# A change to a kernel

A Trainium2 kernel in raw Bass. Each change is traced through the code before it is run; then its result is given, and at the end why.

## The inputs

From the reference program:

~~~python
kernel_name = 'mk_xattn_ffn_d2_seqx_r4_43a457'
~~~

The reference program's inputs, by name, type and shape:

~~~text
x: float32 [16, 256, 256]
ctx_1024: float32 [16, 256, 256]
L0_xattn_igate_w: float32 [8, 768]
L0_xattn_igate_b: float32 [8]
L0_xattn_fgate_w: float32 [8, 768]
L0_xattn_fgate_b: float32 [8]
L0_xattn_ln_scale: float32 [256]
L0_ffn_gate_w: float32 [16, 256]
L0_ffn_Wg: float32 [16, 512, 256]
L0_ffn_Wu: float32 [16, 512, 256]
L0_ffn_Wd: float32 [16, 256, 512]
L0_ffn_Ws_g: float32 [512, 256]
L0_ffn_Ws_u: float32 [512, 256]
L0_ffn_Ws_d: float32 [256, 512]
L1_ffn_Wg: float32 [256, 8]
L1_ffn_bg: float32 [8]
L1_ffn_W1: float32 [8, 256, 1024]
L1_ffn_b1: float32 [8, 1024]
L1_ffn_W2: float32 [8, 1024, 256]
L1_ffn_b2: float32 [8, 256]
L1_ffn_gamma: float32 [256]
L1_ffn_beta: float32 [256]
~~~

## The kernel

This version passes the check below. Parts that the changes do not touch are left out, as marked.

~~~python
import numpy as np
import concourse.bass as bass
from concourse import mybir
from contextlib import ExitStack
FP = mybir.dt.float32
BF = mybir.dt.bfloat16
U32 = mybir.dt.uint32
I32 = mybir.dt.int32
FR = mybir.dt.float32r
ALU = mybir.AluOpType
ACT = mybir.ActivationFunctionType
AX = mybir.AxisListType
B, S, D, NH = 16, 256, 256, 8
# ... lines 14 to 17 left out
TS = 256
TILES = (2 * N + E1 * (TS - 1)) // TS
EPS = 1e-5
REG = N + TS
R32 = float(np.sqrt(32.0))
SLROWS = (E1 * REG + TS + 1023) // 1024 * 1024
# ... lines 24 to 30 left out
    def of(self, *key):
        if not self.end:
            return self.sem, 1
        return self.sem, self.at[key]
    def all(self):
        return self.sem, self.end or 1
class Bank:
    def __init__(self, t):
        self.t, self.until = t, None
    def take(self, sig, *key):
        was, self.until = self.until, (sig, key)
        return was[0].of(*was[1]) if was else None
class Turns:
    def __init__(self, banks):
        self.banks, self.i, self.got = banks, -1, {}
    def take(self, use, sig, *key):
        self.i = (self.i + 1) % len(self.banks)
        bank = self.banks[self.i]
        self.got[use] = bank.t
        return bank.t, bank.take(sig, *key)
    def of(self, *use):
        return self.got.get(use, self.banks[0].t)
# ... lines 53 to 59 left out
def build(nc, A, out):
    ctx = ExitStack()
    with ctx:
# ... lines 63 to 74 left out
        dZ = dram("dZ", [N + TS, D])
        dSL = dram("dSL", [SLROWS, 16])
        dOUT = dram("dOUT", [N + TS, D])
        quad = ctx.enter_context(nc.psum_tensor("quad", [128, 4, 512], FP))
        banks = [Bank(quad[:, i, :]) for i in range(4)]
        banks += [Bank(ctx.enter_context(nc.psum_tensor(f"pb{i}", [128, 512], FP))) for i in range(4, 8)]
# ... lines 81 to 184 left out
        def pe_stage1(pe):
            pe.wait_ge(*const_g.of("stri"))
            def q_transposed(b):
                bank, was = misc.take(("q", b), a_prep, "qT", b)
# ... lines 189 to 196 left out
            def gates(g):
                bank, was = misc.take(("gate", g), v_prep, "rows", g)
# ... lines 199 to 213 left out
            def gate_cols(g):
                pe.wait_ge(*a_prep.of("wf", g))
                srcs = [r_a[:, 0:128], r_a[:, 128:256], r_ee[:, 0:128], r_ee[:, 128:256], r_wf[:, 0:128], r_wf[:, 128:256]]
                for i0, i1 in ((0, 4), (4, 6)):
                    bank, was = misc.take(("cols", g, i0), a_prep, "cols", g, i0)
# ... lines 219 to 254 left out
            def h_transposed(b):
                bank, was = misc.take(("H", b), v_tail, b, "Hl")
# ... lines 257 to 264 left out
            def router(b):
                bank, was = misc.take(("lg", b), a_tail, "lg", b)
# ... lines 267 to 280 left out
            def up(p, f, m):
                if p or f:
                    pe.wait_ge(*(a_ffn.of("gelu", *prev(p, f)) if m == 0 else v_ffn.of("gf", *prev(p, f))))
# ... lines 284 to 294 left out
            def down(p, tt):
                bank, was = misc.take(("dn", p, tt), v_ffn, "ys", p, tt)
# ... lines 297 to 307 left out
            def scores_transposed(r):
                bank, was = misc.take(("sc", r), a_rt, "sc", r)
# ... lines 310 to 315 left out
            def picks_transposed(r):
                bank, was = misc.take(("ix", r), v_rt, "idx", r)
# ... lines 318 to 402 left out
        def dve_stage1(v):
# ... lines 404 to 527 left out
            def gate_up(p, f):
                v.wait_ge(*a_ffn.of("gelu", p, f))
# ... lines 530 to 693 left out
        def act_stage1(a):
# ... lines 695 to 699 left out
            def forget_log(g):
# ... lines 701 to 703 left out
                a.activation(r_l[:, :], r_l[:, :], ACT.Ln, bias=ones[:, 0:1]).then_inc(*a_prep.up("ln", g))
            def forget_exp(g):
                a.wait_ge(*v_prep.of("t", g))
                a.activation(r_ee[:, :], r_t[:, :], ACT.Exp, scale=-1.0)
                a.activation(r_wf[:, 0:128], r_a[:, 0:128], ACT.Exp, bias=r_nM[:, 127:128])
                a.activation(r_wf[:, 128:256], r_nM[:, 128:256], ACT.Exp, bias=r_M[:, 127:128]).then_inc(*a_prep.up("wf", g))
            def cols_copy(g):
# ... lines 711 to 717 left out
                a.activation(cols[g % 2][:, 2:4, :], bank[:, 256:512].rearrange("p (i t) -> p i t", i=2), ACT.Identity,
                             scale=R32, bias=epsc[:, 0:1]).then_inc(*a_prep.up("cols", g, 0))
# ... lines 720 to 729 left out
            def decay(b, c):
# ... lines 731 to 738 left out
                for h in range(NH):
                    col = 32 * (b % 4) + h
                    ins = a.activation(Dm[b % 2][:, c, h, :], MB[b % 2][:, h, 128 * c:128 * c + 128], ACT.Exp,
                                       bias=cols[b // 4 % 2][:, c, col:col + 1])
# ... lines 743 to 759 left out
            def gelu(p, f):
# ... lines 761 to 763 left out
                a.activation(gs[f % 2][:, :], banks[4].t[:, :], ACT.Gelu).then_inc(*a_ffn.up("gelu", p, f))
# ... lines 765 to 778 left out
            for s in STEPS1:
# ... lines 780 to 783 left out
                if s % 2 == 0:
                    if p is not None:
                        h_round(p, 0)
                        gelu(p, 1)
# ... lines 788 to 795 left out
                    if p is not None:
                        gelu(p, 2)
# ... lines 798 to 803 left out
                    if p is not None:
                        gelu(p, 3)
# ... lines 806 to 813 left out
                    if p1 is not None:
                        gelu(p1, 0)
# ... lines 816 to 1045 left out
        def pe_stage2(pe):
            def x_transposed(x, bp):
                bank, was = tb_ex.take((x, bp), v_ex, "xl", x, bp)
# ... lines 1049 to 1054 left out
            def up(x, f, m):
                bank = banks[2 * m + f % 2]
                was = bank.take(*((a_ex, "gelu", x, f) if m == 0 else (v_ex, "gf", x, f)))
# ... lines 1058 to 1070 left out
            def down(x, tt):
                bank, was = yb_ex.take((x, tt), a_ex, "y", x, tt)
# ... lines 1073 to 1096 left out
        def dve_stage2(v):
# ... lines 1098 to 1106 left out
            def gate_up(x, f):
                v.wait_ge(*a_ex.of("gelu", x, f))
# ... lines 1109 to 1119 left out
            for x in range(E0):
# ... lines 1121 to 1130 left out
                if x == 3:
                    v.wait_ge(*sl_g.of("rows"))
                    v.tensor_scalar(sli[:, :], sli[:, :], TS - 1, None, ALU.bitwise_and).then_inc(*v_sl.up("in tile"))
                    v.wait_ge(*v_sl.of("in tile"))
                    v.tensor_scalar(slz[:, :, 1:2].bitcast(I32), sli[:, :].unsqueeze(2), N, None, ALU.add).then_inc(*v_sl.up("empty"))
        def act_stage2(a):
# ... lines 1137 to 1148 left out
            def gelu(x, f):
# ... lines 1150 to 1152 left out
                a.activation(eg[f % 2][:, :], banks[f % 2].t[:, :], ACT.Gelu).then_inc(*a_ex.up("gelu", x, f))
# ... lines 1154 to 1168 left out
            for x in range(E0 + 1):
                for f in range(4):
                    if x < E0:
                        gelu(x, f)
# ... lines 1173 to 1235 left out
        FULL, PARTS = 2 * N // TS, E1 - 1
# ... lines 1237 to 1250 left out
        before = M4.ring("before", 2, [128, 8, 5])
# ... lines 1252 to 1302 left out
        def pe_stage3(pe):
            def own_scores(b):
                bank, was = sb3.take((b,), v_l1, "S", b)
# ... lines 1306 to 1315 left out
            def attend(b):
                bank, was = qb3.take((b,), v_l1, "x3", b)
# ... lines 1318 to 1321 left out
                s, q_ = S3[b % 6], Q3[b // 2 % 2][:, chunks(b), :]
                pe.matmul(bank[:, 0:256], s[:, 0, :], q_[:, 0, :], start=True, stop=True)
                pe.matmul(bank[:, 256:512], s[:, 1, :], q_[:, 0, :], start=True, stop=False)
                pe.matmul(bank[:, 256:512], s[:, 2, :], q_[:, 1, :], start=False, stop=True).then_inc(*pe_l1.up("Q", b))
            def z_transposed(b):
                bank, was = tb3.take((b,), a_l1, "zT", b)
# ... lines 1328 to 1336 left out
            def logits(j):
                was = banks[6].take(v_l1, "l", j)
# ... lines 1339 to 1348 left out
            def places(j):
                was = banks[7].take(v_r3, j, "place")
# ... lines 1351 to 1376 left out
            was = banks[6].take(v_r3, "cnt")
            pe.wait_ge(*was)
            pe.matmul(banks[6].t[:, 0:8], ones[:, 0:128], before[(PAIRS - 1) % 2][:, :, 4], start=True, stop=True).then_inc(*pe_l1.up("n"))
        def dve_stage3(v):
# ... lines 1381 to 1462 left out
                v.tensor_tensor_scan(flat5(before[p % 2]), flat5(carry), flat5(firsts[p % 2]), 0.0, ALU.mult, ALU.add).then_inc(*v_r3.up(p, "before"))
# ... lines 1464 to 1493 left out
            v.tensor_scalar(t256[:, :], ti[:, :], float(TS), None, ALU.mult).then_inc(*v_r3.up("tables"))
# ... lines 1495 to 1542 left out
            v.scalar_tensor_tensor(out=hi[:, :, :], in0=per_row(t256), scalar=float(TS), in1=per_expert(1), op0=ALU.add, op1=ALU.min).then_inc(*v_r3.up("hi"))
# ... lines 1544 to 1569 left out
            v.tensor_scalar(key[:, :, :], val[:, :, :], float(TS // 2), 0.0, ALU.add, ALU.min).then_inc(*v_r3.up("back"))
# ... lines 1571 to 1593 left out
        def act_stage3(a):
            a.dma_start(w1r[:, :, :], A["L1g"].rearrange("(k p) e -> p k e", p=128)).then_inc(*r3_ld.up("w", by=16))
            a.dma_start(bgr[:, :], to_all(A["bg"], E1)).then_inc(*r3_ld.up("b", by=16))
            def normed(dst, kind, key, b):
                j = b // 2
                a.wait_ge(*v_l1.of(*(("zb", j) if kind == 0 else ("xb", j) if j < 4 else ("zb", j - 2))))
                for c in range(2 * (b % 2), 2 * (b % 2) + 2):
                    ins = a.activation(dst[:, c, :], x2[j % 4][:, c, :], ACT.Identity, scale=sm3[j % 2][:, kind, c, 8:9],
                                       bias=sm3[j % 2][:, kind, c, 10:11])
# ... lines 1603 to 1609 left out
            def add_q(b):
# ... lines 1611 to 1613 left out
                for c in range(2 * (b % 2), 2 * (b % 2) + 2):
                    ins = a.activation(x[:, c, :], x[:, c, :], ACT.Identity, scale=s[:, c, 11:12], bias=s[:, c, 10:11])
# ... lines 1616 to 1634 left out
            for i in STEPS:
# ... lines 1636 to 1649 left out
                if i == 2:
                    a.wait_ge(*c3_g.of("zer"))
                    for d_ in (dOUT, dZ):
                        a.dma_start(by_chunk(d_[N:N + TS, :]), zer[:, :, :]).then_inc(*pad_st.up("zer", by=16))
# ... lines 1654 to 1700 left out
            ctxT_in(0)
            ctxT_in(1)
            for s in sc_st:
                sp.wait_ge(*s.all())
            x_in(0)
            x_in(1)
            ctxT_in(2)
            x_in(2)
            ctxT_in(3)
            x_in(3)
            ctxT_in(4)
            for i in STEPS:
                if at(i) is not None:
                    sp.wait_ge(*v_l1.of("x3", 2 * i + 1))
                    sp.dma_start(by_chunk(out[pair_rows(i), :]), x2[i % 4][:, :, :]).then_inc(*x3_st[i % 4].up(i, by=16))
                    if i and at(i + 4) is not None:
                        ctxT_in(i + 4)
                    sp.wait_ge(*a_l1.of("z", 2 * i + 1))
                    for d_ in (dZ, dOUT):
                        sp.dma_start(by_chunk(d_[pair_rows(i), :]), z3[i % 3][:, :, :]).then_inc(*z_st[i % 3].up(i, by=16))
                if at(i + 4) is not None:
                    x_in(i + 4)
            for s in (*x3_st, *z_st):
                sp.wait_ge(*s.all())
        M4.st.close()
        M7 = Mem()
        w2r = M7.ring("w2r", 3, [128, 2048])
        w1p = M7.ring("w1p", 2, [128, 2, H1])
        xf = M7.ring("xf", 2, [128, 2, TS // 2])
        xs = M7.ring("xs", 3, [128, 2, D])
        es = M7.ring("es", 6, [128, 2, 2])
        b1c = M7.ring("b1c", 6, [128, 8])
        b2c = M7.ring("b2c", 4, [128, D])
        wh = M7.ring("wh", 3, [128, 1024], FR)
        hh = M7.ring("hh", 2, [128, 4, TS], FR)
        hl = M7.ring("hl", 2, [128, 4, TS], FR)
        xh = M7.ring("xh", 2, [128, 2, TS], FR)
        xl = M7.ring("xl", 2, [128, 2, TS], FR)
        gl = M7.ring("gl", 3, [128, 2, TS])
        wl = M7.ring("wl", 3, [128, 1024], FR)
        y1 = M7.ring("y1", 2, [128, 2, D])
        w1f = W1[:, :, :, :].rearrange("p x k f -> p (x k) f")
        es_ld, b1_ld = ring("tile_loaded", 6), ring("tile_b1_loaded", 6)
        gz_ld = ring("tile_x_gathered", 3)
        b2_ld = ring("tile_b2_loaded", 4)
        w2_ld = ring("tile_w2_loaded", 3)
        w1p_ld = ring("part_w1_loaded", 2)
        sy_st = sig("tile_y_added")
        pe_t, v_t, a_t = sig("pe_tile"), sig("dve_tile"), sig("act_tile")
        ab4 = in_turn(banks[1:4])
        UNITS = []
        for i in range(VISITS):
            UNITS.append((i, 1, 0))
            if i:
                UNITS.append((i - 1, 2, 1))
            UNITS += [(i, 1, 1), (i, 2, 0)]
        UNITS.append((VISITS - 1, 2, 1))
        UNIT = {u: n for n, u in enumerate(UNITS)}
        def hidden(i, half):
            return (2 * i + half) % 2
        def width(i):
            return TS if ORDER[i] < FULL else TS // 2
        def blocks(i):
            return range(width(i) // 128)
        def whole(i):
            return width(i) < TS
        def remainder(i):
            return ORDER[i] - FULL
        def pe_stage4(pe):
            def x_transposed(i):
                was = banks[0].take(a_t, "xh", i) if whole(i) else banks[0].take(v_t, "xl", i)
                if was:
                    pe.wait_ge(*was)
                pe.wait_ge(*gz_ld[i % 3].of(i))
                tv = banks[0].t[:, :].rearrange("p (k t) -> p k t", k=2)
                for k in range(2):
                    for c in blocks(i):
                        ins = pe.transpose(tv[:, k, 128 * c:128 * c + 128], xs[i % 3][:, c, 128 * k:128 * k + 128], ident[:, :])
                ins.then_inc(*pe_t.up("x", i))
            def up(i, half):
# ... lines 1781 to 1789 stand in the diff
                            pe.wait_ge(*a_t.of("xh", i))
                    elif q_ == 0:
                        pe.wait_ge(*v_t.of("w", n))
                        if half == 0:
                            pe.wait_ge(*v_t.of("xl", i))
                    for c in range(2):
# ... lines 1796 to 1802 stand in the diff
                        for ww, xx in ((vh, xh), (vh, xl), (vl, xh)):
                            for k in range(2):
                                ins = pe.matmul(bank[:, TS * c:TS * c + width(i)], ww[:, k, fs], xx[i % 2][:, k, 0:width(i)], start=m == 0, stop=m == 5)
                                m += 1
                    ins.then_inc(*pe_t.up("up", i, half, q_))
            def down(i, half):
                n = UNIT[i, 2, half]
                s = hidden(i, half)
                for tt in blocks(i):
                    bank = banks[4 + 2 * (i % 2) + tt]
                    if half == 0:
                        was = bank.take(v_t, "y", i, tt)
                        if was:
                            pe.wait_ge(*was)
                    if tt == 0:
                        pe.wait_ge(*v_t.of("w", n))
                        pe.wait_ge(*v_t.of("hl", i, half, 1))
                    m = 0
                    for c in range(4):
                        for a_, b_ in ((hh, wh), (hh, wl), (hl, wh)):
                            ins = pe.matmul(bank.t[:, 0:256], a_[s][:, c, 128 * tt:128 * tt + 128], b_[n % 3][:, 256 * c:256 * c + 256],
                                            start=half == 0 and m == 0, stop=half == 1 and m == 11)
                            m += 1
                ins.then_inc(*pe_t.up("dn", i, half))
            x_transposed(0)
            for i, kind, half in UNITS:
                if kind == 1:
                    up(i, half)
                    if half == 0 and i + 1 < VISITS:
                        x_transposed(i + 1)
                else:
                    down(i, half)
        def freed(n):
            i, kind, half = UNITS[n]
            return ("up", i, half, 1) if kind == 1 else ("dn", i, half)
        def w1_src(r, half):
            return w1f[:, bass.ds(r * 2, 2), 512 * half:512 * half + 512]
        def w2_src(i, half):
            return w2r[i % 3][:, 1024 * half:1024 * half + 1024]
        def w_dst(t, kind):
            return t[:, :].rearrange("p (k f) -> p k f", k=2) if kind == 1 else t[:, :]
        def dve_stage4(v):
            regs = {}
            def expert(i):
                if i not in regs:
                    regs[i] = v.value_load(te[0:1, 0, ORDER[i]:ORDER[i] + 1], min_val=0, max_val=E1 - 1)
                    regs.pop(i - 2, None)
                return regs[i]
            def w_low(n):
                i, kind, half = UNITS[n]
                if whole(i) and kind == 1:
                    return
                if n >= 3:
                    v.wait_ge(*pe_t.of(*freed(n - 3)))
                src = w1_src(expert(i), half) if kind == 1 else w2_src(i, half)
                if (kind, half) == (2, 1):
                    v.wait_ge(*w2_ld[i % 3].of(i))
                    v.tensor_copy(w_dst(wh[n % 3], kind), src).then_inc(*v_t.up("wh", n))
                    v.wait_ge(*v_t.of("wh", n))
                else:
                    v.wait_ge(*a_t.of("w", n))
                v.tensor_tensor(w_dst(wl[n % 3], kind), src, w_dst(wh[n % 3], kind), ALU.subtract).then_inc(*v_t.up("w", n))
            def x_low(i):
                if whole(i):
                    return
                v.wait_ge(*a_t.of("xh", i))
                v.tensor_tensor(xl[i % 2][:, :, :], banks[0].t[:, :].rearrange("p (k t) -> p k t", k=2), xh[i % 2][:, :, :],
                                ALU.subtract).then_inc(*v_t.up("xl", i))
            w_low(0)
            w_low(1)
            x_low(0)
            for n, (i, kind, half) in enumerate(UNITS):
                if n + 2 < len(UNITS):
                    w_low(n + 2)
                if kind == 1:
                    for q_ in range(2):
                        v.wait_ge(*a_t.of("hh", i, half, q_))
                        w = slice(0, width(i))
                        v.tensor_tensor(hl[hidden(i, half)][:, 2 * q_:2 * q_ + 2, w], gl[(2 * (2 * i + half) + q_) % 3][:, :, w],
                                        hh[hidden(i, half)][:, 2 * q_:2 * q_ + 2, w], ALU.subtract).then_inc(*v_t.up("hl", i, half, q_))
                    if half == 0 and i + 1 < VISITS:
                        x_low(i + 1)
                elif half == 1:
                    v.wait_ge(*pe_t.of("dn", i, 1))
                    v.wait_ge(*b2_ld[i % 4].of(i))
                    if i >= 2:
                        v.wait_ge(*sy_st.of(i - 2))
                    for tt in blocks(i):
                        v.tensor_tensor(y1[i % 2][:, tt, :], banks[4 + 2 * (i % 2) + tt].t[:, 0:256], b2c[i % 4][:, :], ALU.add).then_inc(*v_t.up("y", i, tt))
                    tt = blocks(i)[-1]
                    v.wait_ge(*v_t.of("y", i, tt))
                    v.tensor_scalar(y1[i % 2][:, tt, :], y1[i % 2][:, tt, :], es[i % 6][:, tt, 0:1], None, ALU.mult).then_inc(*v_t.up("yw", i))
        def act_stage4(a):
            regs = {}
            def expert(i):
                if i not in regs:
                    if i == FIRST:
                        a.wait_ge(*v_r3.of("part tiles"))
                    regs[i] = a.value_load(te[0:1, 0, ORDER[i]:ORDER[i] + 1], min_val=0, max_val=E1 - 1)
                    regs.pop(i - 2, None)
                return regs[i]
            def w_high(n):
                i, kind, half = UNITS[n]
                if (kind, half) != (2, 1) and not (whole(i) and kind == 1):
                    if n >= 3:
                        a.wait_ge(*pe_t.of(*freed(n - 3)))
                    if kind == 2:
                        a.wait_ge(*w2_ld[i % 3].of(i))
                    src = w1_src(expert(i), half) if kind == 1 else w2_src(i, half)
                    a.copy(w_dst(wh[n % 3], kind), src).then_inc(*a_t.up("w", n))
            def x_high(i):
                a.wait_ge(*pe_t.of("x", i))
                if whole(i):
                    if remainder(i) >= 2:
                        a.wait_ge(*pe_t.of("up", ORDER.index(ORDER[i] - 2), 1, 1))
                    a.copy(xf[remainder(i) % 2][:, :, :], banks[0].t[:, :].rearrange("p (k t) -> p k t", k=2)[:, :, 0:width(i)]).then_inc(*a_t.up("xh", i))
                    return
                if i >= 2:
                    a.wait_ge(*pe_t.of("up", i - 2, 1, 1))
                a.copy(xh[i % 2][:, :, :], banks[0].t[:, :].rearrange("p (k t) -> p k t", k=2)).then_inc(*a_t.up("xh", i))
            for s in (w1_ld, pad_st, *x3_st, *z_st):
                a.wait_ge(*s.all())
            a.wait_ge(*v_r3.of("full tiles"))
            w_high(0)
            w_high(1)
            x_high(0)
            for n, (i, kind, half) in enumerate(UNITS):
                if n + 2 < len(UNITS):
                    w_high(n + 2)
                if kind == 1:
# ... lines 1933 to 1939 stand in the diff
                            j = m - 3
# ... lines 1941 to 1947 stand in the diff
                            a.wait_ge(*pe_t.of("dn", i - 1, half))
                        a.copy(hh[hidden(i, half)][:, 2 * q_:2 * q_ + 2, 0:width(i)], g_[:, :, 0:width(i)]).then_inc(*a_t.up("hh", i, half, q_))
                    if half == 0 and i + 1 < VISITS:
                        x_high(i + 1)
                elif half == 1 and width(i) == TS:
                    a.wait_ge(*v_t.of("y", i, 0))
                    a.activation(y1[i % 2][:, 0, :], y1[i % 2][:, 0, :], ACT.Copy, scale=es[i % 6][:, 0, 0:1]).then_inc(*a_t.up("yw", i))
        def pool_stage4(g):
            def gather(i):
                if i >= 3:
                    g.wait_ge(*pe_t.of("x", i - 3))
                g.wait_ge(*es_ld[i % 6].of(i))
                for c in blocks(i):
                    g.indirect_dma_start(out=xs[i % 3][:, c, :], out_offset=None, in_=dZ[:, :],
                                         in_offset=bass.IndirectOffsetOnAxis(ap=es[i % 6][:, c, 1:2].bitcast(U32), axis=0)
                                         ).then_inc(*gz_ld[i % 3].up(i, by=16))
            g.wait_ge(*pad_st.all())
            for i in range(3):
                gather(i)
            for i in range(VISITS):
                if i + 3 < VISITS:
                    gather(i + 3)
                if i == 4:
                    g.wait_ge(*ln_ld.all())
                if 0 <= i - 4 < B:
                    g.dma_start(by_chunk(out[rows(i - 4), :]), bet[:, :].unsqueeze(1).to_broadcast([128, 2, D]), accum_op=ALU.add
                                ).then_inc(*beta_st.up(i - 4, by=16))
                for tt in reversed(blocks(i)):
                    g.wait_ge(*(v_t if tt == blocks(i)[-1] else a_t).of("yw", i))
                    if i and tt == blocks(i)[-1]:
                        g.wait_ge(*sy_st.of(i - 1))
                    g.indirect_dma_start(out=dOUT[:, :], out_offset=bass.IndirectOffsetOnAxis(ap=es[i % 6][:, tt, 1:2].bitcast(U32), axis=0),
                                         in_=y1[i % 2][:, tt, :], in_offset=None, compute_op=ALU.add).then_inc(*sy_st.up(i, by=16))
            g.wait_ge(*sy_st.all())
            g.wait_ge(*beta_st.all())
        def sp_stage4(sp):
            def entries(i):
                if i >= 6:
                    sp.wait_ge(*sy_st.of(i - 6))
                if i == FIRST:
                    sp.wait_ge(*v_r3.of("part tiles"))
                r = sp.value_load(te[0:1, 1, ORDER[i]:ORDER[i] + 1], min_val=0, max_val=E1 * REG)
                sp.dma_start(es[i % 6][:, 0:len(blocks(i)), :], dSL[bass.ds(r, width(i)), 0:2].rearrange("(c p) d -> p c d", p=128)).then_inc(*es_ld[i % 6].up(i, by=16))
            def biases(i):
                r = sp.value_load(te[0:1, 0, ORDER[i]:ORDER[i] + 1], min_val=0, max_val=E1 - 1)
                if i >= 6:
                    sp.wait_ge(*a_t.of("gelu", i - 6, 1, 1))
                sp.dma_start(b1c[i % 6][:, :], A["b1"][bass.ds(r, 1), :, :].rearrange("a p c -> (a p) c")).then_inc(*b1_ld[i % 6].up(i, by=16))
                if i >= 4:
                    sp.wait_ge(*v_t.of("y", i - 4, blocks(i - 4)[-1]))
                sp.dma_start(b2c[i % 4][:, :], A["b2"][bass.ds(r, 1), :].to_broadcast([128, D])).then_inc(*b2_ld[i % 4].up(i, by=16))
            def second_w(i):
                r = sp.value_load(te[0:1, 0, ORDER[i]:ORDER[i] + 1], min_val=0, max_val=E1 - 1)
                if i >= 3:
                    sp.wait_ge(*v_t.of("w", UNIT[i - 3, 2, 1]))
                sp.dma_start(w2r[i % 3][:, :], A["W2"][bass.ds(r, 1), :, :].rearrange("a p c -> (a p) c")).then_inc(*w2_ld[i % 3].up(i, by=16))
            def first_w(i):
                j = remainder(i)
                r = sp.value_load(te[0:1, 0, ORDER[i]:ORDER[i] + 1], min_val=0, max_val=E1 - 1)
                if j >= 2:
                    sp.wait_ge(*pe_t.of("up", ORDER.index(ORDER[i] - 2), 1, 1))
                sp.dma_start(w1p[j % 2][:, :, :], A["W1"][bass.ds(r, 1), :, :].rearrange("a (k p) f -> p (a k) f", p=128)
                             ).then_inc(*w1p_ld[j % 2].up(j, by=16))
            sp.wait_ge(*sx_st.all())
            sp.wait_ge(*v_r3.of("full tiles"))
            for i in range(VISITS + 3):
                if i >= 3:
                    second_w(i - 3)
                    if whole(i - 3):
                        first_w(i - 3)
                if i < VISITS:
                    entries(i)
                if 2 <= i < VISITS + 2:
                    biases(i - 2)
                if i == 5:
                    sp.dma_start(gam[:, :], to_all(A["gamma"], D)).then_inc(*ln_ld.up("g", by=16))
                    sp.dma_start(bet[:, :], to_all(A["beta"], D)).then_inc(*ln_ld.up("b", by=16))
        M7.st.close()
        M8 = Mem()
        fsm = M8.ring("fsm", PAIRS, [128, 4, 16])
# ... lines 2028 to 2083 left out
        def act_stage5(a):
# ... lines 2085 to 2090 left out
            def squares(j):
                a.wait_ge(*v_f.of("m", j))
                for c in range(4):
                    ins = a.activation(banks[c].t[:, 0:256], zc[j][:, c, :], ACT.Square, bias=fsm[j][:, c, 11:12], accum_out=fsm[j][:, c, 13:14])
                ins.then_inc(*a_f.up("squares", j))
            for j in range(PAIRS):
                s = fsm[j]
                a.wait_ge(*v_f.of("b", j))
                for c in range(4):
# ... lines 2100 to 2102 left out
                    ins = a.activation(nc_[j % 4][:, c, :], zc[j][:, c, :], ACT.Identity, scale=s[:, c, 8:9], bias=s[:, c, 10:11])
# ... lines 2104 to 2197 left out
~~~

## The check

Each version is built for the chip and then run in the instruction-level simulator with its race detector on. The run must end, and the outputs must be finite and agree with the reference within bounds. A version can fail by a data race, a semaphore race, a deadlock, NaN or inf, wrong values, a read of memory that it has not written, or a refusal by the build. The simulator fills memory that was never written with NaN and refuses most reads of bytes that still belong to an earlier tile. The race detector takes semaphore waits and drains, with what follows from them, as order. Queue order serves between TensorE's matmuls and transposes, except in the row-tile case below; on another engine it does not order a compute instruction's write after an earlier compute instruction's read, whatever the distance. It also counts as data races, when nothing orders them, two engines on one PSUM bank and 32-partition quadrant, reads included; two matmuls from different row tiles of one tiling mode into one bank and quadrant; and two Pool instructions in which different Q7 cores both read or both write the same 16 partitions, the cores being counted from each operand's start partition. A wait on an engine's compute instruction covers its earlier compute instructions. Most reads of SBUF or PSUM bytes last written under another tensor's name are refused, padding included.

## Change 1, to the kernel above

~~~diff
--- before.py
+++ after.py
@@ -1781,9 +1781,10 @@
                 n = UNIT[i, 1, half]
                 vh, vl = (t[n % 3][:, :].rearrange("p (k f) -> p k f", k=2) for t in (wh, wl))
                 for q_ in range(2):
-                    bank, was = ab4.take((i, half, q_), a_t, "gelu", i, half, q_)
-                    if was:
-                        pe.wait_ge(*was)
+                    if q_ == 0 or not whole(i):
+                        bank, was = ab4.take((i, half, q_), a_t, "gelu", i, half, 1 if whole(i) else q_)
+                        if was:
+                            pe.wait_ge(*was)
                     if q_ == 0 and whole(i):
                         if half == 0:
                             pe.wait_ge(*w1p_ld[remainder(i) % 2].of(remainder(i)))
@@ -1796,7 +1797,7 @@
                         fs = slice(128 * (2 * q_ + c), 128 * (2 * q_ + c) + 128)
                         if whole(i):
                             for k in range(2):
-                                ins = pe.matmul(bank[:, TS * c:TS * c + width(i)], w1p[remainder(i) % 2][:, k, 512 * half:512 * half + 512][:, fs],
+                                ins = pe.matmul(bank[:, fs], w1p[remainder(i) % 2][:, k, 512 * half:512 * half + 512][:, fs],
                                                 xf[remainder(i) % 2][:, k, :], start=k == 0, stop=k == 1)
                             continue
                         m = 0
@@ -1933,7 +1934,7 @@
                     for q_ in range(2):
                         m = 2 * (2 * i + half) + q_
                         g_ = gl[m % 3]
-                        a.wait_ge(*pe_t.of("up", i, half, q_))
+                        a.wait_ge(*pe_t.of("up", i, half, 1 if whole(i) else q_))
                         if q_ == 0 and half == 0:
                             a.wait_ge(*b1_ld[i % 6].of(i))
                         if m >= 3:
@@ -1941,7 +1942,9 @@
                             a.wait_ge(*v_t.of("hl", j // 4, j // 2 % 2, j % 2))
                         for c in range(2):
                             cc = 4 * half + 2 * q_ + c
-                            ins = a.activation(g_[:, c, 0:width(i)], ab4.of(i, half, q_)[:, TS * c:TS * c + width(i)], ACT.Gelu, bias=b1c[i % 6][:, cc:cc + 1])
+                            c0 = 2 * q_ + c
+                            pre = ab4.of(i, half, 0)[:, 128 * c0:128 * c0 + 128] if whole(i) else ab4.of(i, half, q_)[:, TS * c:TS * c + TS]
+                            ins = a.activation(g_[:, c, 0:width(i)], pre, ACT.Gelu, bias=b1c[i % 6][:, cc:cc + 1])
                         ins.then_inc(*a_t.up("gelu", i, half, q_))
                         a.wait_ge(*a_t.of("gelu", i, half, q_))
                         if q_ == 0 and i:
~~~

### Trace

1. The hunks, in order.
- Hunk 1, `pe_stage4.up`: for `whole(i)` visits, one `ab4` bank (`banks[1:4]`) is taken per half, at `q_ == 0`, and released on `a_t` `("gelu", i, half, 1)`. Full visits still take one bank per `q_`.
- Hunk 2: the whole-visit matmul output moves from `bank[:, TS*c:TS*c+width(i)]` to `bank[:, fs]`.
- Hunk 3, `act_stage4`: for whole visits both `q_` wait on `pe_t` `("up", i, half, 1)`.
- Hunk 4: the Gelu input becomes `pre`, taken from `ab4.of(i, half, 0)[:, 128*c0:128*c0+128]` for whole visits and `ab4.of(i, half, q_)[:, TS*c:TS*c+TS]` for full ones.

2. Shapes and columns. `whole(i)` means `width(i) = TS // 2 = 128`. `fs = slice(128*(2*q_+c), ...+128)` gives these columns:
- (q_, c) = (0,0): 0:128
- (0,1): 128:256
- (1,0): 256:384
- (1,1): 384:512

The bank is [128, 512] fp32, so 512 columns fill it exactly and nothing crosses into the next bank. `xf[...][:, k, :]` has 128 columns, matching the output width. ScalarE uses `c0 = 2*q_ + c`, the same four ranges, and writes `g_[:, c, 0:128]`. For full visits `width(i) = TS`, so `TS*c:TS*c+TS` equals the old slice. `cc = 4*half + 2*q_ + c` is unchanged and still pairs bias column with weight chunk `512*half + fs`.

3. Is `bank` defined at `q_ == 1` on a whole visit? It is a local of `up`, set in trip `q_ == 0` of the same call and kept. `ab4.got` receives key `(i, half, 0)` only, and ScalarE asks `ab4.of(i, half, 0)` for whole visits, so the fallback `self.banks[0].t` is not what gets read once the key is recorded. Full visits record and read `(i, half, 0)` and `(i, half, 1)`.

4. Do four groups in one bank spoil each other? Each group is `start=k == 0, stop=k == 1`, two matmuls back to back. The Trainium skill, PSUM — Partial Sum Buffer, states that a `first_mm` matmul clears the written-bits of the whole bank, not the data, and warns about two groups open at once. Run by hand:
- (0,0): k=0 clears the bits and writes 0:128; k=1 adds.
- (0,1): k=0 clears the bits and writes 128:256; 0:128 keeps its finished data; k=1 adds onto bits just set.
- (1,0) and (1,1) go the same way.

Matmuls complete in program order, as that page states, so each group is closed before the next `start`. All matmuls use 128 contraction rows, so there is a single row tile.

5. Does ScalarE read the bank while TensorE still writes its other half? This is the hazard that packing creates: Gelu of `q_ = 0` on 0:256 against matmuls of `q_ = 1` on 256:512, same bank and quadrants. Hunk 3 makes the first Gelu wait on `pe_t.of("up", i, half, 1)`, raised by `ins.then_inc(*pe_t.up("up", i, half, q_))` on the last matmul of `q_ = 1`. The `continue` leaves only the `c` trip, so `ins` is that matmul and the increment is still reached. The wait covers the earlier matmuls too. Both Gelu rounds come after all eight writes.

6. Does the next user overwrite the bank too early? `until` is `("gelu", i, half, 1)`, raised on the last activation of `q_ = 1`, which covers the `q_ = 0` activations on the same engine. Take a full visit a followed by whole visits b and c, with the turn index starting at 0:
- up(a,0): `banks` index 1, 2; up(a,1): 3, 1
- up(b,0): 2, waits gelu(a,0,1); up(b,1): 3, waits gelu(a,1,0)
- up(c,0): 1, waits gelu(a,1,1); up(c,1): 2, waits gelu(b,0,1)

A full visit after whole ones receives `was = gelu(i, half, 1)` in the same manner. Each take waits for the last reader of that bank. Neither VectorE nor another ScalarE line of stage 4 touches `banks[1:4]`: `x_low` and `x_high` use `banks[0]`, and `y` uses `banks[4..7]`.

7. Can the later ScalarE wait close a cycle? TensorE must finish `q_ = 1` of a whole unit without gelu(i, half, 0). In `q_ = 1` there is now no take. The other printed waits are under `q_ == 0` (`w1p_ld`, `a_t "xh"`), and the `elif q_ == 0` branch is for full visits. Unit order is (i,1,0), (i-1,2,1), (i,1,1), (i,2,0).
- up(i,0) needs `xh(i)`, which ScalarE issues in unit (i-1,1,0), earlier in its stream. It also needs a gelu from a take three turns back, which belongs to an earlier unit.
- ScalarE reaches that earlier gelu after `w_high(n+2)`, which waits on `freed(n-1)`, an earlier TensorE unit.
- ScalarE in unit n then waits for up(i, half, 1), which is unit n on TensorE. `w_high(n+2)` before it needs only unit n-1.
- `a.wait_ge(pe_t "dn", i-1, half)` is unchanged. dn(i-1,0) precedes up(i,0), and dn(i-1,1) precedes up(i,1).
- down(i-1,1) needs `hl(i-1,1,1)`, which VectorE makes after ScalarE unit (i-1,1,1), whose up is already issued.

Every edge listed here points to an earlier unit, or from TensorE to ScalarE within the unit.

8. What goes with the removed take? For whole `q_ = 1` the old `pe.wait_ge(*was)` guarded a separate bank that is no longer written. The question is whether it also ordered anything else.
- The `q_ = 1` matmuls read `w1p` and `xf`, covered by the waits at `q_ == 0`, `half == 0`.
- Refills of `w1p` and `xf` wait on `pe_t.of("up", ORDER.index(ORDER[i]-2), 1, 1)`, which is still raised.
- `gl[m % 3]` is guarded by `v_t "hl"` of `m - 3`, and `hh` by `"dn"`, both direct waits on ScalarE.
- `wh`/`wl` reuse waits on `freed(n-3)`, which for a `kind == 1` unit has key `("up", i, half, 1)` and is still raised.

None of these leaned on the dropped wait.

9. Semaphores. No increment is added or removed. `("up", i, half, 0)` is still raised and simply has no waiter on whole visits. `pe_t` and `a_t` each have one incrementing engine in the printed lines. The repeated wait at `q_ = 1` is on an already reached value.

10. Hand-over to stage 5. `squares` writes `banks[c].t[:, 0:256]` for c = 0..3 from ScalarE. The last TensorE writes to `banks[1:4]` are each awaited by ScalarE before its Gelu, so those later writes follow them. The ordering against ScalarE's own last Gelu reads runs through `a.wait_ge(*a_t.of("gelu", i, half, q_))` directly after each round. The remaining stage boundary lines are left out.

11. Written bytes. Every column ScalarE reads, 0:512 of the taken bank on 128 partitions, is written by this unit's matmuls under the same tensor before the read. A PSUM source for an activation is legal, with offsets multiples of 512 bytes.

12. Weighing. Columns match between writer and reader, the accumulation groups are sequential, the release key names the last reader, and no cycle forms. The riskiest new access is the `q_ = 0` Gelu reading a bank that the `q_ = 1` matmuls also write. It is closed by `a.wait_ge(*pe_t.of("up", i, half, 1 if whole(i) else q_))`. The arithmetic is unchanged, so the version should pass.

Verdict before the run: it passes the check (chance of passing: 93 in 100).

### Result

The version passed the check. It also gave the right result on a Trainium2 chip.

## Why change 1 passed

A near version failed with a data race:

~~~text
PsumBankConflict: PSUM bank conflict (core 0): Activation READ(quad) and the earlier PE WRITE(quad) both use PSUM bank 3, partitions 0-31, and nothing orders them: the earlier instruction is PE instruction #4467 and engine Activation is only synchronized with PE instructions through #4463.
Prior Instruction I-5551 :  PE Matmult out=[dt.float32@quad_set+1920:[[2048, 128], [1, 128]]] in=[dt.float32@xf0_set+128:[[256, 128], [1, 128]], dt.float32@w1p0_set+1408:[[2048, 128], [1, 128]]] start_tensor_calc=False stop_tensor_calc=True tile_size=(128, 128) tile_position=(0, 0)  update:S[pe_tile]++1
[cut]
~~~

From that version to this one:

~~~diff
--- before.py
+++ after.py
@@ -1935,5 +1935,5 @@
                         m = 2 * (2 * i + half) + q_
                         g_ = gl[m % 3]
-                        a.wait_ge(*pe_t.of("up", i, half, q_))
+                        a.wait_ge(*pe_t.of("up", i, half, 1 if whole(i) else q_))
                         if q_ == 0 and half == 0:
                             a.wait_ge(*b1_ld[i % 6].of(i))
~~~

For `whole(i)` visits the change packs both `q_` rounds into one `ab4` bank: `bank[:, fs]` covers 0:128 and 128:256 at `q_ == 0`, 256:384 and 384:512 at `q_ == 1`. The rule comes from the Trainium skill, PSUM — Partial Sum Buffer, and from the message: two engines may not use one bank and quadrant unordered, even on disjoint columns. On the chip, if the two accesses happen at the same time, that raises `PSUM_COLLISION` and readers can get wrong data.

The exposed access is the `q_ == 0` Gelu. It is held back by `a.wait_ge(*pe_t.of("up", i, half, 1 if whole(i) else q_))`, which waits for the last of the eight matmuls.

The near version waited on `q_`. The message shows Activation synchronized through #4463 while #4467 is unordered: four instructions apart, matching 2 chunks × 2 `k` of `q_ == 1`. I-5551 writes `quad_set+1920`; 1920 − 3 × 512 = 384, so columns 384:512 of `quad[:, 3, :]`. Its weight offset 1408 = 1024 + 384 gives `k` = 1, `half` = 0. The reader's own line is cut from the message. In stage 4 only the Gelus read `banks[1:4]`, and a read ordered only through #4463, the last matmul of `q_ == 0`, is the `q_ == 0` Gelu.

The old wait was safe in the original kernel because each `q_` took its own bank. Reuse stays safe because the take is released on `("gelu", i, half, 1)`, and the four accumulation groups close one after another.

The trace in hindsight. Step 5 decided it: it named the Gelu of `q_ = 0` against the matmuls of `q_ = 1` in one bank and closed it with the changed wait, the line that separates this version from the near one. Step 3 left open whether the `ab4.of` key is recorded before ScalarE's lookup, which rests on left-out build lines; step 9 covered only printed incrementers, and step 10 rested on left-out stage boundary lines. The correct values and the clean race check settle all three for this run.

To carry over. When several matmul groups are packed into one PSUM bank and quadrant, check that the first reader waits for the last matmul into them, not only for its own columns, or that the later matmuls wait for that reader, and that the bank's release names the last reader.
